# A change to a kernel

A Trainium2 kernel in raw Bass. Each change is traced through the code before it is run; then its result is given, and at the end why.

## The inputs

From the reference program:

~~~python
kernel_name = 'mk_vit_tower_d1_tok_img768_r4_e5d518'
~~~

The reference program's inputs, by name, type and shape:

~~~text
x: float32 [16, 2, 128, 128]
L0_tok_proj_w: float32 [192, 512]
L0_tok_proj_b: float32 [192]
L0_tok_pos_emb: float32 [1, 64, 192]
L0_attn_in_proj_w: float32 [768, 192]
L0_attn_conv_w: float32 [384, 1, 4]
L0_attn_conv_b: float32 [384]
L0_attn_x_proj_w: float32 [80, 384]
L0_attn_dt_proj_w: float32 [384, 48]
L0_attn_dt_proj_b: float32 [384]
L0_attn_A_log: float32 [384, 16]
L0_attn_D: float32 [384]
L0_attn_out_proj_w: float32 [192, 384]
L0_attn_alpha: float32 [384]
L0_attn_feature_gating: float32 [384]
L0_ffn_gate_w: float32 [8, 192]
L0_ffn_w1: float32 [8, 512, 192]
L0_ffn_w2: float32 [8, 192, 512]
L0_ffn_w3: float32 [8, 512, 192]
L0_ffn_ws1: float32 [512, 192]
L0_ffn_ws2: float32 [192, 512]
L0_ffn_ws3: float32 [512, 192]
~~~

## The kernel

This version passes the check below. Parts that the changes do not touch are left out, as marked.

~~~python
import numpy as np
import concourse.bass as bass
import concourse.mybir as mybir
from concourse.alu_op_type import AluOpType as ALU
from contextlib import ExitStack
F32 = mybir.dt.float32
F32R = mybir.dt.float32r
I32 = mybir.dt.int32
U32 = mybir.dt.uint32
ACT = mybir.ActivationFunctionType
AX = mybir.AxisListType
B, C_IN, IMG, PATCH = 16, 2, 128, 16
S = (IMG // PATCH) ** 2
D = 192
DA, DB = 128, D - 128
PD = C_IN * PATCH * PATCH
PK = PD // 128
T = B * S
TT = T // 128
G = 2
GT = T // G
GB = B // G
TPG = TT // G
I = 384
IC = I // 128
N = 16
R = 48
K = 4
NQ = 4
Q = N // NQ
E = 8
HID = 512
HC = HID // 128
SLOT_TILES = 2 * T // 128 + E
TILES = TT + SLOT_TILES
ROW = 2 * DA + 4
FIRST_EXPERT, WEIGHT, TOKEN = 2 * DA, 2 * DA + 1, 2 * DA + 3
EPS = 1e-5
PARAMS = K + 1 + 1 + N + 1 + 1 + 1
P_CW, P_CB, P_DTB, P_A, P_D, P_ALPHA, P_FG = 0, K, K + 1, K + 2, K + 2 + N, K + 3 + N, K + 4 + N
def program(nc, xT_d, projT_d, projb_d, pos_d, inT_d, par_d, xpT_d, dtT_d, outT_d, gateT_d, w13T_d, w2T_d, out_d):
    ctx = ExitStack()
    with ctx:
        def sb(name, shape, dt=F32):
            return ctx.enter_context(nc.sbuf_tensor(name, shape, dt))
        def sem(name):
            return ctx.enter_context(nc.semaphore(name))
        bc_d = nc.dram_tensor("bc_scratch", [2, G * N, GT], F32).ap()
        rows_d = nc.dram_tensor("rows_scratch", [SLOT_TILES * 128, ROW], F32).ap()
        sum_d = nc.dram_tensor("sum_scratch", [T + 128, D], F32).ap()
        STAGE = 3
        front_at = -(-nc.sbuf_base // 32) * 32
        sb("front_memory", [128, 3584])
        at = [front_at]
        def place(name, shape, dt=F32):
            size = -(-4 * int(np.prod(shape[1:])) // 32) * 32
            t = nc.alloc_sbuf_tensor_at(name, shape, dt, offset=at[0])
            at[0] += size
            return t
        projT = place("projT", [128, PK, D])
        inTa = place("inTa", [DA, 2 * I])
# ... lines 62 to 67 left out
        at[0] = front_at
# ... lines 69 to 72 left out
        at[0] = scan_at
# ... lines 74 to 80 left out
        at[0] = scan_at
        w13 = place("w13", [128, E + 1, 3, 2 * HID], F32R)
# ... lines 83 to 92 left out
        before = sb("before", [128, 128])
# ... lines 94 to 128 left out
        info = sb("info", [128, SLOT_TILES, ROW - 2 * DA])
        chosen = sb("chosen", [128, 2, SLOT_TILES])
        weight = sb("weight", [128, SLOT_TILES])
        token = sb("token", [128, SLOT_TILES], I32)
        token_r = sb("token_r", [128, 2], I32)
        xs = sb("xs", [128, 2, 2 * DA])
# ... lines 135 to 137 left out
        at[0] = sg_at
        sa = place("sa", [128, 2, HID])
        hm = place("hm", [128, 2, HID])
        hT = place("hT", [128, 2, HC, 128])
        assert at[0] <= sg_at + 4 * G * IC * GT
        xT = bc[:, :, :, :, :].rearrange("p a b q t -> p (a b q t)")[:, 0:PK * T].rearrange("p (k t) -> p k t", k=PK)
        hp = decays[:, :, :].rearrange("p r n -> p (r n)")[:, 0:G * IC * GB * (S + K - 1)].rearrange(
            "p (g i b s) -> p g i b s", g=G, i=IC, b=GB)
        zeros = states[:, 0, 0:4 * ROW].rearrange("p (s d) -> p s d", s=4)
        ps = ctx.enter_context(nc.psum_tensor("ps", [128, 8, 512], F32))
        def decay(r):
            return decays[:, r, :].rearrange("p (n b s) -> p n b s", n=NQ, b=GB)
        def state(r):
            return states[:, r, :]
        ld_x = [sem(f"ld_x{g}") for g in range(G)]
        ld_proj = sem("ld_proj")
        ld_par = sem("ld_par")
        ld_mid = sem("ld_mid")
        ld_w2 = sem("ld_w2")
        raw_ld = [sem(f"raw_ld{r}") for r in range(STAGE)]
        high_ok = sem("high_ok")
        low_ok = [sem(f"low_ok{half}") for half in range(2)]
        ident_ok = sem("ident_ok")
        pool_c = sem("pool_c")
        dve_c = sem("dve_c")
        act_c = sem("act_c")
        consts_ok = sem("consts_ok")
        patch_mm = sem("patch_mm")
        h0_ok = sem("h0_ok")
        aggr_ok = sem("aggr_ok")
        rstd_ok = sem("rstd_ok")
# ... lines 169 to 190 left out
        state_free = sem("state_free")
# ... lines 192 to 199 left out
        zero_st = sem("zero_st")
# ... lines 201 to 208 left out
        scat_st = sem("scat_st")
# ... lines 210 to 226 left out
        spare_st = sem("spare_st")
        sum_st = sem("sum_st")
        out_st = sem("out_st")
        STEPS = Q * IC
        YBANK = (4, 1)
        OBANK = (0, 7)
        rows_v = rows_d.rearrange("(s p) d -> s p d", p=128)
        sum_v = sum_d.rearrange("(s p) d -> s p d", p=128)
        HALVES = [(e, half) for e in range(E + 1) for half in range(2)]
        FIRST = 4
        FIRST_LATE = 0
        BEFORE_SCATTER = 8
        def halves_at(s):
            first = FIRST + 2 * (s - FIRST_LATE)
            return range(max(first, FIRST), min(first + 2, len(HALVES)))
        def high_part(act, v):
            e, half = HALVES[v]
            act.wait_ge(raw_ld[v % STAGE], raw_count(v))
            act.activation(w13[:, e, 2 * half, :], raw[:, v % STAGE, :], ACT.Copy).then_inc(high_ok, 1)
        def raw_count(v):
            return 16 * sum(1 + HALVES[x][1] for x in range(v % STAGE, v + 1, STAGE))
        def low_part(eng, v):
            e, half = HALVES[v]
            eng.wait_ge(high_ok, v + 1)
            wait(eng, low_ok[half], v // 2)
            rows = slice(DB * half, 128)
            eng.tensor_tensor(w13[rows, e, 1 + half, :], raw[rows, v % STAGE, :],
                              w13[rows, e, 2 * half, :].bitcast(F32), ALU.subtract).then_inc(low_ok[half], 1)
        def wait(eng, signal, count):
            if not isinstance(count, int) or count > 0:
                eng.wait_ge(signal, count)
        block = ctx.enter_context(nc.Block())
        def stage_loop(eng, parts, between=None):
            def step(s, r, ends):
                for lag, part in parts:
                    if not ends or 0 <= s + lag < TILES:
                        part(s + lag, (r + lag) % 2)
            for s in range(-2, TT + 4):
                if between:
                    between(s)
                step(s, s % 2, True)
            with eng.Fori(0, (TILES - TT - 6) // 2) as j:
                for r in range(2):
                    step(j * 2 + (r + TT + 4), r, False)
            for s in range(TILES - 2, TILES + 1):
                step(s, s % 2, True)
        @block.sync
        def _(sp):
            xT_v = xT_d.rearrange("(k p) t -> p k t", p=128)
            sp.dma_start(xT[:, :, 0:GT], xT_v[:, :, 0:GT]).then_inc(ld_x[0], 16)
            sp.dma_start(xT[:, :, GT:T], xT_v[:, :, GT:T]).then_inc(ld_x[1], 16)
            def load_half(v):
                e, half = HALVES[v]
                old = v - STAGE
                wait(sp, low_ok[old % 2], old // 2 + 1)
                if half == 0:
                    sp.dma_start(raw[:, v % STAGE, :], w13T_d[e, 0:DA, :]).then_inc(raw_ld[v % STAGE], 16)
                else:
                    for rows in (slice(0, DB), slice(DB, 128)):
                        sp.dma_start(raw[rows, v % STAGE, :], w13T_d[e, DA:D, :]).then_inc(raw_ld[v % STAGE], 16)
            def load_quad(z, r):
                for b in range(2):
                    sp.dma_start(bc[:, r, b, :, :],
                                 bc_d[b].rearrange("(z q) t -> z q t", q=NQ)[z].partition_broadcast(128)
                                 ).then_inc(bc_ld[r], 16)
            for g in range(G):
                sp.wait_ge(ssm_ok, g + 1)
                for b in range(2):
                    sp.dma_start(bc_d[b, g * N:(g + 1) * N, :],
                                 ssm[R + b * N:R + (b + 1) * N, g, :]).then_inc(bc_st[g], 16)
                if g == 0:
                    sp.wait_ge(patch_mm, TT)
                    sp.wait_ge(bc_st[0], 32)
                    for r in range(2):
                        load_quad(r, r)
            for e in range(E + 1):
                sp.dma_start(w2[:, e, :].rearrange("p (c d) -> p c d", c=HC),
                             w2T_d[e].rearrange("(c p) d -> p c d", p=128)).then_inc(ld_w2, 16)
            sp.wait_ge(dt_lin, IC * G)
            for v in range(STAGE):
                load_half(v)
            sp.wait_ge(bc_st[1], 32)
            with sp.Fori(0, G * Q // 2 - 1) as zz:
                for r in range(2):
                    sp.wait_ge(cs_ok, zz * (2 * IC) + IC * (r + 1))
                    load_quad(zz * 2 + (r + 2), r)
            for v in range(STAGE, halves_at(FIRST_LATE).stop):
                load_half(v)
            def load_rows(n, r):
                wait(sp, xs_tr, n - 1)
                sp.dma_start(xs[:, r, :], rows_v[n][:, 0:2 * DA]).then_inc(xs_ld[r], 16)
            def store_shared(n):
                sp.wait_ge(ysb_ok, n + 1)
                sp.dma_start(sum_v[n], ysb[:, n % 2, :]).then_inc(y_st[n % 2], 16)
            EARLY = TT // 2 + 1
            for n in range(EARLY):
                for v in halves_at(n + FIRST_LATE + 1):
                    load_half(v)
                store_shared(n)
            for v in range(halves_at(EARLY + FIRST_LATE).stop, len(HALVES)):
                load_half(v)
            sp.wait_ge(scat_st, 16 * 2 * TT)
            for n in range(2):
                load_rows(n, n)
            sp.dma_start(info[:, :, :], rows_v[:, :, 2 * DA:].rearrange("s p d -> p s d")).then_inc(info_ld, 16)
            for n in range(EARLY, TT - 1):
                store_shared(n)
            for n in range(2, 4):
                load_rows(n, n % 2)
            store_shared(TT - 1)
            with sp.Fori(0, SLOT_TILES // 2 - 2) as j:
                for r in range(2):
                    load_rows(j * 2 + (r + 4), r)
            sp.wait_ge(sum_st, 16 * SLOT_TILES)
            sp.dma_start(out_d, sum_d[0:T, :]).then_inc(out_st, 16)
            sp.wait_ge(out_st, 16)
        def inverse_deviation(pool, chain, n):
            pool.wait_ge(aggr_ok, n + 1)
            sl = slice(TPG * (n % G), TPG * (n % G) + TPG)
            chain(pool.tensor_scalar(veps[:, sl], mv[:, sl, 1], EPS, 1.0, ALU.add, ALU.mult))
            pool.tensor_tensor(rstd[:, sl], veps[:, sl], neghalf[:, :], ALU.pow).then_inc(rstd_ok, 1)
        def scan_inputs(pool, g):
            with pool.Fori(0, Q // 2) as jj:
                for r in range(2):
                    pool.wait_ge(bc_ld[r], 32 * (Q // 2) * g + 32 + jj * 32)
                    for i in range(IC):
                        n = r * IC + i
                        pool.wait_ge(state_free, STEPS * g + n + 1 + jj * (2 * IC))
                        pool.tensor_tensor(
                            state(n % 3).rearrange("p (n t) -> p n t", n=NQ),
                            u[:, g, i, :].unsqueeze(1).to_broadcast([128, NQ, GT]),
                            bc[:, r, 0, :, :], ALU.mult).then_inc(dbu_ok, 1)
        @block.gpsimd
        def _(pool):
            link = [0]
            def chain(ins):
                link[0] += 1
                ins.then_inc(pool_c, 1)
                pool.wait_ge(pool_c, link[0])
# ... lines 366 to 372 left out
            pool.memset(ones[:, :], 1.0).then_inc(consts_ok, 1)
            pool.iota(iota_i[:, :], pattern=[[1, SLOT_TILES]], base=0, channel_multiplier=0).then_inc(consts_ok, 1)
            chain(pool.iota(token_i[:, :], pattern=[[128, TT + 1]], base=0, channel_multiplier=1))
            pool.tensor_copy(xn[:, :, TOKEN], token_i[:, 0:TT]).then_inc(ids_ok, 1)
            chain(pool.memset(zeros[:, :, :], 0.0))
            pool.tensor_copy(zeros[:, :, TOKEN], token_i[:, TT:TT + 1].to_broadcast([128, 4])).then_inc(zero_ok, 1)
            pool.wait_ge(ident_ok, 2)
            for g in range(G):
                inverse_deviation(pool, chain, g)
            pool.wait_ge(zero_st, 16 * (SLOT_TILES // 4))
            pool.wait_ge(spare_st, 16)
            pool.sem_inc(state_free, 3)
            for g in range(G):
                for i in range(IC):
                    pool.wait_ge(dt_ok, IC * g + i + 1)
                    pool.tensor_tensor(u[:, g, i, :], dt[:, g, i, :], h[:, g, i, :], ALU.mult).then_inc(u_ok, 1)
                pool.wait_ge(u_ok, IC * (g + 1))
                scan_inputs(pool, g)
            for v in range(FIRST):
                wait(pool, low_ok[(v - 1) % 2], (v + 1) // 2)
                low_part(pool, v)
            pool.wait_ge(low_ok[1], FIRST // 2)
            for g in range(G):
                inverse_deviation(pool, chain, G + g)
            for v in range(FIRST, BEFORE_SCATTER, 2):
                low_part(pool, v)
            pool.wait_ge(pos_ok, 1)
            for t in range(TT):
                for k in range(2):
                    pool.indirect_dma_start(
                        out=rows_d, out_offset=bass.IndirectOffsetOnAxis(ap=pos_i[:, k, t:t + 1], axis=0),
                        in_=xn[:, t, :], in_offset=None).then_inc(scat_st, 16)
            def add_result(n, s, r):
                pool.tensor_copy(token_r[:, r:r + 1], token[:, n]).then_inc(token_ok, 1)
                pool.wait_ge(ysb_ok, s + 1)
                wait(pool, sum_st, s * 16 + 16 * -TT)
                pool.wait_ge(token_ok, s + (1 - TT))
                pool.sem_inc(add_start, 1)
                pool.indirect_dma_start(
                    out=sum_d, out_offset=bass.IndirectOffsetOnAxis(ap=token_r[:, r:r + 1], axis=0),
                    in_=ysb[:, r, :], in_offset=None, compute_op=ALU.add).then_inc(sum_st, 16)
            pool.wait_ge(slots_ok, 1)
            for r in range(2):
                pool.wait_ge(y_st[r], 16 * TT // 2)
            for n in range(2):
                add_result(slice(n, n + 1), n + TT, n)
            with pool.Fori(1, SLOT_TILES // 2) as j:
                for r in range(2):
                    add_result(bass.ds(j * 2 + r, 1), j * 2 + (r + TT), r)
        def transposed_to_sbuf(act, n):
            g = n % G
            act.wait_ge(xn_tr, n + 1)
            bank, end = (2, DB) if n < G else (4, 128)
            act.activation(xnT[:, 0, g * GT:(g + 1) * GT], ps[:, bank, :], ACT.Copy).then_inc(xnT_ok, 1)
            act.activation(xnT[0:end, 1, g * GT:(g + 1) * GT], ps[0:end, bank + 1, :], ACT.Copy).then_inc(xnT_ok, 1)
            if n >= G:
                act.wait_ge(xnT_ok, 2 * (n + 1))
        @block.scalar
        def _(act):
            link = [0]
            def chain(ins):
                link[0] += 1
                ins.then_inc(act_c, 1)
                act.wait_ge(act_c, link[0])
            act.dma_start(projT[:, :, :], projT_d.rearrange("(k p) d -> p k d", p=128)).then_inc(ld_proj, 16)
            act.dma_start(projb[:, :], projb_d.partition_broadcast(128)).then_inc(ld_proj, 16)
            for half in range(2):
                act.dma_start(posb[half * S:(half + 1) * S, :], pos_d).then_inc(ld_proj, 16)
            act.dma_start(inTa[:, :], inT_d[0:DA, :]).then_inc(ld_par, 16)
            act.dma_start(inTb[:, :], inT_d[DA:D, :]).then_inc(ld_par, 16)
            act.dma_start(par[:, :, :], par_d.rearrange("(i p) n -> p i n", p=128)).then_inc(ld_par, 16)
            act.dma_start(xpT[:, :, :], xpT_d.rearrange("(i p) n -> p i n", p=128)).then_inc(ld_mid, 16)
            act.dma_start(dtT[:, :], dtT_d).then_inc(ld_mid, 16)
            act.dma_start(outT[:, :, :], outT_d.rearrange("(i p) n -> p i n", p=128)).then_inc(ld_mid, 16)
            act.dma_start(gateTa[:, :], gateT_d[0:DA, :]).then_inc(ld_mid, 16)
            act.dma_start(gateTb[:, :], gateT_d[DA:D, :]).then_inc(ld_mid, 16)
            act.wait_ge(zero_ok, 1)
            for z in range(0, SLOT_TILES, 4):
                act.dma_start(rows_v[z:z + 4].rearrange("s p d -> p s d"), zeros[:, :, :]).then_inc(zero_st, 16)
            act.dma_start(sum_v[TT], zeros[:, 0, 0:D]).then_inc(spare_st, 16)
            def conv_silu(g):
                act.wait_ge(conv_ok, g + 1)
                act.activation(h[:, g, :, :], u[:, g, :, :], ACT.Silu).then_inc(h_ok, 1)
            act.wait_ge(pads_ok, 1)
            for g in range(G):
                transposed_to_sbuf(act, g)
                for m in range(2 * IC):
                    n = 2 * IC * g + m
# ... lines 461 to 485 left out
            for g in range(G):
                act.wait_ge(dt_ok, IC * (g + 1))
                with act.Fori(0, Q // 2) as jj:
                    for n in range(2 * IC):
                        r, i = n // IC, n % IC
                        act.wait_ge(decay_free, STEPS * g + n + 1 + jj * (2 * IC))
                        for q in range(NQ):
                            last = act.activation(
                                decay(n % 2)[:, q, :, 1:],
                                dt[:, g, i, :].rearrange("p (b s) -> p b s", b=GB)[:, :, 1:], ACT.Exp,
                                scale=negA[:, i, :].rearrange("p (j r q) -> p j r q", r=2, q=NQ)[:, jj, r, q:q + 1])
                        last.then_inc(decay_ok, 1)
            act.wait_ge(u_ok, IC * G)
            act.wait_ge(decay_ok, G * STEPS)
            act.wait_ge(state_free, STEPS + 3 + 1)
            for v in range(FIRST):
                high_part(act, v)
            transposed_to_sbuf(act, G)
            def x_high(s, r):
                wait(act, up_c, s - 1)
                if isinstance(s, int) and s < TT:
                    source = xnT[:, :, 128 * s:128 * (s + 1)]
                else:
                    act.wait_ge(xs_tr, s + (1 - TT))
                    source = ps[:, 4, 0:256].rearrange("p (k n) -> p k n", k=2)
                act.activation(xs_high[:, r, :, :], source, ACT.Copy).then_inc(x_high_ok, 1)
            def silu(s, r):
                act.wait_ge(up_a, s + 1)
                wait(act, hm_ok, s - 1)
                act.activation(sa[:, r, :], ps[:, r, :], ACT.Silu).then_inc(sa_ok, 1)
            def h_copy(s, r):
                act.wait_ge(hm_tr, s + 1)
                act.activation(hT[:, r, :, :], ps[:, 5, :].rearrange("p (c n) -> p c n", c=HC),
                               ACT.Copy).then_inc(hT_ok, 1)
            def between(s):
                if s == FIRST_LATE:
                    act.wait_ge(state_free, G * STEPS + 3)
                if s == 0:
                    transposed_to_sbuf(act, G + 1)
                    act.wait_ge(lmax_ok, 1)
                    act.activation(sc[:, :, :], lg[:, :, :], ACT.Exp).then_inc(lexp_ok, 1)
                for v in halves_at(s):
                    high_part(act, v)
            stage_loop(act, [(1, silu), (2, x_high), (0, h_copy)], between)
        @block.vector
        def _(dve):
            link = [0]
            def chain(ins):
                link[0] += 1
                ins.then_inc(dve_c, 1)
                dve.wait_ge(dve_c, link[0])
            def layer_norm(n):
                tiles = range(TPG * (n % G), TPG * (n % G) + TPG)
                for t in tiles:
                    last = dve.bn_stats(stats[:, t, :], h0[:, t, :])
                chain(last)
                for t in tiles:
                    last = dve.bn_aggr(mv[:, t, :], stats[:, t, :])
                last.then_inc(aggr_ok, 1)
            def normed(n):
                dve.wait_ge(rstd_ok, n + 1)
                for t in range(TPG * (n % G), TPG * (n % G) + TPG):
                    if n >= G:
                        dve.tensor_scalar(xn[:, t, D:2 * DA], h0[:, t, DA:], mv[:, t, 0:1], rstd[:, t:t + 1],
                                          ALU.subtract, ALU.mult)
                    dve.tensor_scalar(xn[:, t, 0:D], h0[:, t, :], mv[:, t, 0:1], rstd[:, t:t + 1],
                                      ALU.subtract, ALU.mult).then_inc(xn_ok, 1)
            dve.memset(hp[:, :, :, :, 0:K - 1].rearrange("p g i b s -> p (g i b) s"), 0.0).then_inc(pads_ok, 1)
            dve.wait_ge(ld_proj, 64)
# ... lines 555 to 568 left out
            def scan_coefficients(g):
                dve.wait_ge(xp_mm, g + 1)
                dve.tensor_copy(ssm[:, g, :], ps[0:R + 2 * N, 0, :]).then_inc(ssm_ok, 1)
# ... lines 572 to 593 left out
            for g in range(G):
                for i in range(IC):
# ... lines 596 to 598 left out
                    end = dt[:, g, i, S - 1::S]
                    dve.tensor_scalar(end, end, par[:, i, P_ALPHA:P_ALPHA + 1], None, ALU.mult).then_inc(dt_ok, 1)
            dve.wait_ge(expA_ok, 1)
            dve.tensor_scalar(negA[:, :, :], negA[:, :, :], -1.0, None, ALU.mult).then_inc(negA_ok, 1)
# ... lines 603 to 616 left out
            for g in range(G):
                dve.wait_ge(state_free, STEPS * (g + 1) + 3)
                for i in range(IC):
                    dve.tensor_tensor(sg[:, g, i, :], ps[:, YBANK[g] + i, :], sg[:, g, i, :], ALU.mult).then_inc(yevac, 1)
                dve.wait_ge(yevac, IC * (g + 1))
                for i in range(IC):
                    end = sg[:, g, i, S - 1::S]
                    dve.tensor_scalar(end, end, par[:, i, P_FG:P_FG + 1], None, ALU.mult).then_inc(y_ok, 1)
            dve.wait_ge(xn_tr, G)
            for g in range(G):
# ... lines 627 to 633 left out
            def over_e(ap):
                return ap.unsqueeze(2).to_broadcast([128, TT, E])
            def second_rows():
                normed(G + 1)
            def shifted_logits():
                dve.wait_ge(lg_mm, G)
                chain(dve.tensor_copy(lg[:, :, :], ps[:, 7, 0:TT * E].rearrange("p (t e) -> p t e", t=TT)))
                chain(dve.tensor_reduce(red[:, 0, :], lg[:, :, :], AX.X, ALU.max))
                dve.tensor_tensor(lg[:, :, :], lg[:, :, :], over_e(red[:, 0, :]), ALU.subtract).then_inc(lmax_ok, 1)
            def top_two():
                dve.wait_ge(lexp_ok, 1)
                chain(dve.tensor_reduce(red[:, 1, :], sc[:, :, :], AX.X, ALU.add))
                chain(dve.reciprocal(red[:, 1, :], red[:, 1, :]))
                chain(dve.tensor_tensor(sc[:, :, :], sc[:, :, :], over_e(red[:, 1, :]), ALU.mult))
                for t in range(TT):
                    last = dve.max(m8[:, t, :], sc[:, t, :])
                chain(last)
                for t in range(TT):
                    last = dve.max_index(ix[:, t, :], m8[:, t, :], sc[:, t, :])
                chain(last)
            def one_hots():
                for k in range(2):
                    last = dve.tensor_copy(ixf[:, k, :], ix[:, :, k])
# ... lines 657 to 663 left out
                for t in range(TT):
# ... lines 665 to 667 left out
                    else:
                        ins.then_inc(mcum_ok, 1)
            def token_weights():
                chain(dve.tensor_tensor(red[:, 2, :], m8[:, :, 0], m8[:, :, 1], ALU.add))
                chain(dve.tensor_scalar(red[:, 2, :], red[:, 2, :], 1e-20, None, ALU.add))
                chain(dve.reciprocal(red[:, 2, :], red[:, 2, :]))
                dve.wait_ge(ids_ok, 1)
                dve.tensor_copy(xn[:, :, FIRST_EXPERT], ixf[:, 0, :])
                for k in range(2):
                    last = dve.tensor_tensor(xn[:, :, WEIGHT + k], m8[:, :, k], red[:, 2, :], ALU.mult)
                chain(last)
            def tile_counts():
                dve.wait_ge(rank_mm, 1)
                dve.tensor_copy(rank[:, :, :], ps[:, 4, 0:TT * E].rearrange("p (t e) -> p t e", t=TT))
                chain(dve.tensor_copy(cnt[:, :], ps[:, 4, TT * E:(TT + 1) * E]))
                gt_v = gt[:, :].rearrange("p (e k) -> p e k", k=TT)
                chain(dve.tensor_tensor(gt_v, cnt[:, :].unsqueeze(2).to_broadcast([128, E, TT]),
                                        steps[:, :].unsqueeze(1).to_broadcast([128, E, TT]), ALU.is_gt))
                chain(dve.tensor_reduce(ntile[:, :], gt_v, AX.X, ALU.add))
                chain(dve.tensor_tensor_scan(tend[:, :], ones[:, 0:E], ntile[:, :], 0.0, ALU.mult, ALU.add))
                chain(dve.tensor_tensor(base[:, :], tend[:, :], ntile[:, :], ALU.subtract))
            def slots():
                chain(dve.tensor_scalar(base[:, :], base[:, :], 128.0, None, ALU.mult))
                chain(dve.tensor_tensor(rank[:, :, :], rank[:, :, :],
                                        base[:, :].unsqueeze(1).to_broadcast([128, TT, E]), ALU.add))
                for k in range(2):
                    last = dve.tensor_tensor(hot[:, k, :, :], hot[:, k, :, :], rank[:, :, :], ALU.mult)
                chain(last)
                chain(dve.tensor_reduce(posf[:, :, :], hot[:, :, :, :], AX.X, ALU.add))
                dve.tensor_copy(pos_i[:, :, :], posf[:, :, :]).then_inc(pos_ok, 1)
            def tile_experts():
                chain(dve.tensor_tensor(tcmp[:, :, :], iota[:, :].unsqueeze(2).to_broadcast([128, SLOT_TILES, E]),
                                        tend[:, :].unsqueeze(1).to_broadcast([128, SLOT_TILES, E]), ALU.is_ge))
                chain(dve.tensor_reduce(tef[:, :], tcmp[:, :, :], AX.X, ALU.add))
                chain(dve.tensor_scalar(tef[:, :], tef[:, :], float(E - 1), None, ALU.min))
                dve.tensor_copy(te[:, :], tef[:, :]).then_inc(te_ok, 1)
            def slot_weights():
                dve.wait_ge(info_ld, 16)
                dve.tensor_copy(token[:, :], info[:, :, TOKEN - 2 * DA])
# ... lines 707 to 716 left out
            def x_low(s, r):
                dve.wait_ge(x_high_ok, s + 1)
                if isinstance(s, int) and s < TT:
                    source = xnT[:, :, 128 * s:128 * (s + 1)]
                else:
                    source = ps[:, 4, 0:256].rearrange("p (k n) -> p k n", k=2)
                dve.tensor_tensor(xs_low[:, r, :, :], source, xs_high[:, r, :, :].bitcast(F32),
                                  ALU.subtract).then_inc(x_low_ok, 1)
            def gated(s, r):
                dve.wait_ge(up_c, s + 1)
                dve.wait_ge(sa_ok, s + 1)
                dve.tensor_tensor(hm[:, r, :], ps[:, 2 + r, :], sa[:, r, :], ALU.mult).then_inc(hm_ok, 1)
            def result(s, r):
                dve.wait_ge(down_mm, s + 1)
                if isinstance(s, int) and s < TT:
                    wait(dve, y_st[r], 16 * (s // 2))
                    dve.tensor_tensor(ysb[:, r, :], ps[:, 6 + r, 0:D], h0[:, s, :], ALU.add).then_inc(ysb_ok, 1)
                    return
                if not isinstance(s, int) or s >= TT + 2:
                    dve.wait_ge(sum_st, s * 16 + -16 * (TT + 1))
                n = slice(s - TT, s - TT + 1) if isinstance(s, int) else bass.ds(s + -TT, 1)
                dve.tensor_tensor(ysb[:, r, :], ps[:, 6 + r, 0:D], weight[:, n].to_broadcast([128, D]),
                                  ALU.mult).then_inc(ysb_ok, 1)
            def between(s):
                for stage in {-1: (second_rows,), 0: (shifted_logits, top_two), 1: (one_hots,), 2: (token_weights, tile_counts),
                              3: (slots,), 4: (tile_experts,), TT + 1: (slot_weights,)}.get(s, ()):
                    stage()
                for v in halves_at(s):
                    if v % 2 or v >= BEFORE_SCATTER:
                        low_part(dve, v)
            stage_loop(dve, [(1, gated), (2, x_low), (-1, result)], between)
        @block.tensor
        def _(pe):
            def transposes(n):
                g = n % G
                pe.wait_ge(xn_ok, TPG * (n + 1))
                if n:
                    pe.wait_ge(xnT_ok, 2 * n)
                bank, end = (2, DB) if n < G else (4, 128)
                for q in range(TPG):
                    t = TPG * g + q
                    pe.transpose(ps[:, bank, 128 * q:128 * (q + 1)], xn[:, t, 0:DA], ident[:, :])
                    last = pe.transpose(ps[0:end, bank + 1, 128 * q:128 * (q + 1)], xn[:, t, DA:DA + end], ident[:, :])
                last.then_inc(xn_tr, 1)
            pe.wait_ge(ld_proj, 64)
# ... lines 762 to 771 left out
            for g in range(G):
# ... lines 773 to 776 left out
                for m in range(2 * IC):
# ... lines 778 to 782 left out
                    pe.matmul(ps[:, 4 + n % 4, :], inTb[:, 128 * m:128 * (m + 1)], xnT[0:DB, 1, GT * g:GT * (g + 1)],
                              start=False, stop=True).then_inc(in_mm, 1)
            pe.wait_ge(ld_mid, 80)
            pe.wait_ge(h0_ok, TT)
# ... lines 787 to 799 left out
            for g in range(G):
                pe.wait_ge(*((hidden_ok, 2 * IC * G), (dt_lin, IC * G))[g])
                for i in range(IC):
                    pe.matmul(ps[:, YBANK[g] + i, :], diagD[:, i, :], h[:, g, i, :], start=True, stop=True)
                with pe.Fori(0, Q // 2) as jj:
                    for n in range(2 * IC):
                        pe.wait_ge(cs_ok, STEPS * g + n + 1 + jj * (2 * IC))
                        for q in range(NQ):
                            last = pe.matmul(ps[:, YBANK[g] + n % IC, :], ident[:, :], state(n % 3)[:, q * GT:(q + 1) * GT],
                                             start=False, stop=True, skip_group_check=True)
                        last.then_inc(state_free, 1)
            for t in range(TT):
                g, q = t // TPG, t % TPG
                if q == 0:
                    pe.wait_ge(y_ok, IC * (g + 1))
                if t >= 2:
                    pe.wait_ge(h1_ok, t - 1)
                for i in range(IC):
                    last = pe.matmul(ps[:, OBANK[t % 2], 0:D], sg[:, g, i, 128 * q:128 * (q + 1)], outT[:, i, :],
                                     start=(i == 0), stop=(i == IC - 1))
                last.then_inc(op_mm, 1)
            pe.wait_ge(h1_ok, TT)
            def rows_and_logits(g):
                transposes(G + g)
                pe.wait_ge(xnT_ok, 2 * (G + g + 1))
                for t in range(TPG * g, TPG * (g + 1)):
                    o = ps[:, 7, t * E:(t + 1) * E]
                    pe.matmul(o, xnT[:, 0, 128 * t:128 * (t + 1)], gateTa[:, :], start=True, stop=False)
                    last = pe.matmul(o, xnT[0:DB, 1, 128 * t:128 * (t + 1)], gateTb[:, :], start=False, stop=True)
                last.then_inc(lg_mm, 1)
            def x_transposes(s, r):
                if isinstance(s, int) and s < TT:
                    return
                pe.wait_ge(xs_ld[r], s * 8 + (16 - 8 * r - 8 * TT))
                pe.wait_ge(x_low_ok, s)
                pe.transpose(ps[:, 4, 0:128], xs[:, r, 0:DA], ident[:, :])
                pe.transpose(ps[:, 4, 128:256], xs[:, r, DA:], ident[:, :]).then_inc(xs_tr, 1)
            def expert(weights, s):
                if isinstance(s, int) and s < TT:
                    return weights[:, 0]
                n = slice(s - TT, s - TT + 1) if isinstance(s, int) else bass.ds(s + -TT, 1)
                return weights[:, 1:E + 1][:, pe.value_load(te[0:1, n], min_val=0, max_val=E - 1)]
            def up(s, r):
                we = expert(w13, s)
                pe.wait_ge(x_low_ok, s + 1)
                wait(pe, hm_ok, s - 1)
                high, low = xs_high[:, r, :, :], xs_low[:, r, :, :]
                for c, done in ((0, up_a), (1, up_c)):
                    o = ps[:, 2 * c + r, :]
                    wh, wl, ends = (we[:, k, c * HID:(c + 1) * HID] for k in range(3))
                    pe.matmul(o, high[:, 0, :], wh, start=True, stop=False)
                    pe.matmul(o, high[:, 0, :], wl, start=False, stop=False)
                    pe.matmul(o, low[:, 0, :], wh, start=False, stop=False)
                    pe.matmul(o, low[:, 0, :], wl, start=False, stop=False)
                    pe.matmul(o, high[:, 1, :], ends, start=False, stop=False)
                    pe.matmul(o, low[:, 1, :], ends, start=False, stop=True).then_inc(done, 1)
            def h_transposes(s, r):
                pe.wait_ge(hm_ok, s + 1)
                wait(pe, hT_ok, s)
                for c in range(HC):
                    last = pe.transpose(ps[:, 5, 128 * c:128 * (c + 1)], hm[:, r, 128 * c:128 * (c + 1)], ident[:, :])
                last.then_inc(hm_tr, 1)
            def down(s, r):
                we = expert(w2, s)
                pe.wait_ge(hT_ok, s + 1)
                wait(pe, ysb_ok, s - 1)
                for c in range(HC):
                    last = pe.matmul(ps[:, 6 + r, 0:D], hT[:, r, c, :], we[:, c * D:(c + 1) * D],
                                     start=(c == 0), stop=(c == HC - 1))
                last.then_inc(down_mm, 1)
            def between(s):
                if s == -2:
                    rows_and_logits(0)
                    pe.wait_ge(ld_w2, 16 * (E + 1))
                    for half in range(2):
                        pe.wait_ge(low_ok[half], 1)
                if s == 0:
                    rows_and_logits(1)
                if s == 2:
                    pe.wait_ge(mcum_ok, 1)
                    pe.wait_ge(consts_ok, 3)
                    o = ps[:, 4, 0:(TT + 1) * E]
                    pe.matmul(o, ones[:, :], mcum[:, :, :].rearrange("p t e -> p (t e)"), start=True, stop=True)
                    pe.matmul(o[:, 0:TT * E], before[:, :], msum[:, :, :].rearrange("p t e -> p (t e)"),
                              start=False, stop=True, skip_group_check=True).then_inc(rank_mm, 1)
                if s == TT - 1:
                    pe.wait_ge(te_ok, 1)
                    for half in range(2):
                        pe.wait_ge(low_ok[half], E + 1)
            stage_loop(pe, [(1, up), (2, x_transposes), (0, h_transposes), (-1, down)], between)
_ARRAYS = ("xT", "projT", "projb", "pos", "inT", "params", "xpT", "dtT", "outT", "gateT", "w13T", "w2T")
def kernel(x, L0_tok_proj_w, L0_tok_proj_b, L0_tok_pos_emb, L0_attn_in_proj_w, L0_attn_conv_w, L0_attn_conv_b,
           L0_attn_x_proj_w, L0_attn_dt_proj_w, L0_attn_dt_proj_b, L0_attn_A_log, L0_attn_D, L0_attn_out_proj_w,
           L0_attn_alpha, L0_attn_feature_gating, L0_ffn_gate_w, L0_ffn_w1, L0_ffn_w2, L0_ffn_w3,
           L0_ffn_ws1, L0_ffn_ws2, L0_ffn_ws3):
    import concourse.bacc as bacc
    from concourse.bass_utils import run_bass_kernel_spmd
    a = np.asarray
    col = lambda v: a(v).reshape(I, 1)
    side = IMG // PATCH
    w1 = np.concatenate([a(L0_ffn_ws1)[None], a(L0_ffn_w1)]).transpose(0, 2, 1)
    w3 = np.concatenate([a(L0_ffn_ws3)[None], a(L0_ffn_w3)]).transpose(0, 2, 1)
    laid = {
        "xT": (a(x).reshape(B, C_IN, side, PATCH, side, PATCH).transpose(0, 1, 2, 4, 3, 5)
               .reshape(T, PD).T),
        "projT": a(L0_tok_proj_w).T,
        "projb": a(L0_tok_proj_b),
        "pos": a(L0_tok_pos_emb)[0],
        "inT": a(L0_attn_in_proj_w).T,
        "params": np.concatenate([a(L0_attn_conv_w)[:, 0], col(L0_attn_conv_b), col(L0_attn_dt_proj_b),
                                  a(L0_attn_A_log), col(L0_attn_D), col(L0_attn_alpha),
                                  col(L0_attn_feature_gating)], axis=1),
        "xpT": a(L0_attn_x_proj_w).T,
        "dtT": a(L0_attn_dt_proj_w).T,
        "outT": a(L0_attn_out_proj_w).T,
        "gateT": a(L0_ffn_gate_w).T,
        "w13T": np.concatenate([w1, w3], axis=2),
        "w2T": np.concatenate([a(L0_ffn_ws2)[None], a(L0_ffn_w2)]).transpose(0, 2, 1),
    }
    laid = {n: np.ascontiguousarray(v) for n, v in laid.items()}
    nc = bacc.Bacc("TRN2", target_bir_lowering=False, num_devices=1)
    args = [nc.dram_tensor("in_" + n, laid[n].shape, F32, kind="ExternalInput").ap() for n in _ARRAYS]
    out = nc.dram_tensor("out", (T, D), F32, kind="ExternalOutput").ap()
    program(nc, *args, out)
    r = run_bass_kernel_spmd(nc, [{"in_" + n: v for n, v in laid.items()}], core_ids=[0])
    return r.results[0]["out"].reshape(B, S, D)
~~~

## The check

Each version is built for the chip and then run in the instruction-level simulator with its race detector on. The run must end, and the outputs must be finite and agree with the reference within bounds. A version can fail by a data race, a semaphore race, a deadlock, NaN or inf, wrong values, a read of memory that it has not written, or a refusal by the build. The simulator fills memory that was never written with NaN and refuses most reads of bytes that still belong to an earlier tile.

## Change 1, to the kernel above

~~~diff
--- before.py
+++ after.py
@@ -31,7 +31,7 @@
 E = 8
 HID = 512
 HC = HID // 128
-SLOT_TILES = 2 * T // 128 + E
+SLOT_TILES = (2 * T + E * 127) // 128
 TILES = TT + SLOT_TILES
 ROW = 2 * DA + 4
 FIRST_EXPERT, WEIGHT, TOKEN = 2 * DA, 2 * DA + 1, 2 * DA + 3
@@ -156,7 +156,7 @@
         ld_w2 = sem("ld_w2")
         raw_ld = [sem(f"raw_ld{r}") for r in range(STAGE)]
         high_ok = sem("high_ok")
-        low_ok = [sem(f"low_ok{half}") for half in range(2)]
+        low_ok = sem("low_ok")
         ident_ok = sem("ident_ok")
         pool_c = sem("pool_c")
         dve_c = sem("dve_c")
@@ -233,12 +233,10 @@
         rows_v = rows_d.rearrange("(s p) d -> s p d", p=128)
         sum_v = sum_d.rearrange("(s p) d -> s p d", p=128)
         HALVES = [(e, half) for e in range(E + 1) for half in range(2)]
-        FIRST = 4
-        FIRST_LATE = 0
-        BEFORE_SCATTER = 8
-        def halves_at(s):
-            first = FIRST + 2 * (s - FIRST_LATE)
-            return range(max(first, FIRST), min(first + 2, len(HALVES)))
+        IN_H_DT, IN_U, BEFORE_SCATTER = 4, 6, 8
+        def late_halves(s):
+            first = BEFORE_SCATTER + 2 * (s - 2)
+            return range(max(first, BEFORE_SCATTER), min(first + 2, len(HALVES)))
         def high_part(act, v):
             e, half = HALVES[v]
             act.wait_ge(raw_ld[v % STAGE], raw_count(v))
@@ -248,26 +246,28 @@
         def low_part(eng, v):
             e, half = HALVES[v]
             eng.wait_ge(high_ok, v + 1)
-            wait(eng, low_ok[half], v // 2)
+            wait(eng, low_ok, v)
             rows = slice(DB * half, 128)
             eng.tensor_tensor(w13[rows, e, 1 + half, :], raw[rows, v % STAGE, :],
-                              w13[rows, e, 2 * half, :].bitcast(F32), ALU.subtract).then_inc(low_ok[half], 1)
+                              w13[rows, e, 2 * half, :].bitcast(F32), ALU.subtract).then_inc(low_ok, 1)
         def wait(eng, signal, count):
             if not isinstance(count, int) or count > 0:
                 eng.wait_ge(signal, count)
         block = ctx.enter_context(nc.Block())
+        LOOP_START = TT + 5
+        assert (TILES - 2 - LOOP_START) % 2 == 0
         def stage_loop(eng, parts, between=None):
             def step(s, r, ends):
                 for lag, part in parts:
                     if not ends or 0 <= s + lag < TILES:
                         part(s + lag, (r + lag) % 2)
-            for s in range(-2, TT + 4):
+            for s in range(-2, LOOP_START):
                 if between:
                     between(s)
                 step(s, s % 2, True)
-            with eng.Fori(0, (TILES - TT - 6) // 2) as j:
-                for r in range(2):
-                    step(j * 2 + (r + TT + 4), r, False)
+            with eng.Fori(0, (TILES - 2 - LOOP_START) // 2) as j:
+                for s in range(LOOP_START, LOOP_START + 2):
+                    step(j * 2 + s, s % 2, False)
             for s in range(TILES - 2, TILES + 1):
                 step(s, s % 2, True)
         @block.sync
@@ -277,8 +277,7 @@
             sp.dma_start(xT[:, :, GT:T], xT_v[:, :, GT:T]).then_inc(ld_x[1], 16)
             def load_half(v):
                 e, half = HALVES[v]
-                old = v - STAGE
-                wait(sp, low_ok[old % 2], old // 2 + 1)
+                wait(sp, low_ok, v - STAGE + 1)
                 if half == 0:
                     sp.dma_start(raw[:, v % STAGE, :], w13T_d[e, 0:DA, :]).then_inc(raw_ld[v % STAGE], 16)
                 else:
@@ -310,7 +309,7 @@
                 for r in range(2):
                     sp.wait_ge(cs_ok, zz * (2 * IC) + IC * (r + 1))
                     load_quad(zz * 2 + (r + 2), r)
-            for v in range(STAGE, halves_at(FIRST_LATE).stop):
+            for v in range(STAGE, BEFORE_SCATTER + STAGE):
                 load_half(v)
             def load_rows(n, r):
                 wait(sp, xs_tr, n - 1)
@@ -320,11 +319,10 @@
                 sp.dma_start(sum_v[n], ysb[:, n % 2, :]).then_inc(y_st[n % 2], 16)
             EARLY = TT // 2 + 1
             for n in range(EARLY):
-                for v in halves_at(n + FIRST_LATE + 1):
-                    load_half(v)
+                for v in late_halves(n + 1):
+                    if v + STAGE < len(HALVES):
+                        load_half(v + STAGE)
                 store_shared(n)
-            for v in range(halves_at(EARLY + FIRST_LATE).stop, len(HALVES)):
-                load_half(v)
             sp.wait_ge(scat_st, 16 * 2 * TT)
             for n in range(2):
                 load_rows(n, n)
@@ -334,9 +332,10 @@
             for n in range(2, 4):
                 load_rows(n, n % 2)
             store_shared(TT - 1)
-            with sp.Fori(0, SLOT_TILES // 2 - 2) as j:
-                for r in range(2):
-                    load_rows(j * 2 + (r + 4), r)
+            load_rows(4, 0)
+            with sp.Fori(0, (SLOT_TILES - 5) // 2) as j:
+                for n in range(5, 7):
+                    load_rows(j * 2 + n, n % 2)
             sp.wait_ge(sum_st, 16 * SLOT_TILES)
             sp.dma_start(out_d, sum_d[0:T, :]).then_inc(out_st, 16)
             sp.wait_ge(out_st, 16)
@@ -379,7 +378,7 @@
             pool.wait_ge(ident_ok, 2)
             for g in range(G):
                 inverse_deviation(pool, chain, g)
-            pool.wait_ge(zero_st, 16 * (SLOT_TILES // 4))
+            pool.wait_ge(zero_st, 16 * -(-SLOT_TILES // 4))
             pool.wait_ge(spare_st, 16)
             pool.sem_inc(state_free, 3)
             for g in range(G):
@@ -388,13 +387,12 @@
                     pool.tensor_tensor(u[:, g, i, :], dt[:, g, i, :], h[:, g, i, :], ALU.mult).then_inc(u_ok, 1)
                 pool.wait_ge(u_ok, IC * (g + 1))
                 scan_inputs(pool, g)
-            for v in range(FIRST):
-                wait(pool, low_ok[(v - 1) % 2], (v + 1) // 2)
+            for v in range(IN_U):
                 low_part(pool, v)
-            pool.wait_ge(low_ok[1], FIRST // 2)
+            pool.wait_ge(low_ok, IN_U)
             for g in range(G):
                 inverse_deviation(pool, chain, G + g)
-            for v in range(FIRST, BEFORE_SCATTER, 2):
+            for v in range(IN_U, BEFORE_SCATTER):
                 low_part(pool, v)
             pool.wait_ge(pos_ok, 1)
             for t in range(TT):
@@ -414,11 +412,10 @@
             pool.wait_ge(slots_ok, 1)
             for r in range(2):
                 pool.wait_ge(y_st[r], 16 * TT // 2)
-            for n in range(2):
-                add_result(slice(n, n + 1), n + TT, n)
-            with pool.Fori(1, SLOT_TILES // 2) as j:
-                for r in range(2):
-                    add_result(bass.ds(j * 2 + r, 1), j * 2 + (r + TT), r)
+            add_result(slice(0, 1), TT, 0)
+            with pool.Fori(0, SLOT_TILES // 2) as j:
+                for n in range(1, 3):
+                    add_result(bass.ds(j * 2 + n, 1), j * 2 + (n + TT), n % 2)
         def transposed_to_sbuf(act, n):
             g = n % G
             act.wait_ge(xn_tr, n + 1)
@@ -448,7 +445,8 @@
             act.dma_start(gateTb[:, :], gateT_d[DA:D, :]).then_inc(ld_mid, 16)
             act.wait_ge(zero_ok, 1)
             for z in range(0, SLOT_TILES, 4):
-                act.dma_start(rows_v[z:z + 4].rearrange("s p d -> p s d"), zeros[:, :, :]).then_inc(zero_st, 16)
+                end = min(z + 4, SLOT_TILES)
+                act.dma_start(rows_v[z:end].rearrange("s p d -> p s d"), zeros[:, 0:end - z, :]).then_inc(zero_st, 16)
             act.dma_start(sum_v[TT], zeros[:, 0, 0:D]).then_inc(spare_st, 16)
             def conv_silu(g):
                 act.wait_ge(conv_ok, g + 1)
@@ -498,7 +496,10 @@
             act.wait_ge(u_ok, IC * G)
             act.wait_ge(decay_ok, G * STEPS)
             act.wait_ge(state_free, STEPS + 3 + 1)
-            for v in range(FIRST):
+            for v in range(IN_H_DT):
+                high_part(act, v)
+            act.wait_ge(state_free, G * STEPS + 3)
+            for v in range(IN_H_DT, IN_U):
                 high_part(act, v)
             transposed_to_sbuf(act, G)
             def x_high(s, r):
@@ -518,13 +519,14 @@
                 act.activation(hT[:, r, :, :], ps[:, 5, :].rearrange("p (c n) -> p c n", c=HC),
                                ACT.Copy).then_inc(hT_ok, 1)
             def between(s):
-                if s == FIRST_LATE:
-                    act.wait_ge(state_free, G * STEPS + 3)
+                if s == -1:
+                    for v in range(IN_U, BEFORE_SCATTER):
+                        high_part(act, v)
+                    transposed_to_sbuf(act, G + 1)
                 if s == 0:
-                    transposed_to_sbuf(act, G + 1)
                     act.wait_ge(lmax_ok, 1)
                     act.activation(sc[:, :, :], lg[:, :, :], ACT.Exp).then_inc(lexp_ok, 1)
-                for v in halves_at(s):
+                for v in late_halves(s):
                     high_part(act, v)
             stage_loop(act, [(1, silu), (2, x_high), (0, h_copy)], between)
         @block.vector
@@ -738,12 +740,11 @@
                 dve.tensor_tensor(ysb[:, r, :], ps[:, 6 + r, 0:D], weight[:, n].to_broadcast([128, D]),
                                   ALU.mult).then_inc(ysb_ok, 1)
             def between(s):
-                for stage in {-1: (second_rows,), 0: (shifted_logits, top_two), 1: (one_hots,), 2: (token_weights, tile_counts),
-                              3: (slots,), 4: (tile_experts,), TT + 1: (slot_weights,)}.get(s, ()):
+                for stage in {-1: (second_rows,), 0: (shifted_logits, top_two, one_hots),
+                              1: (token_weights, tile_counts, slots), 2: (tile_experts,), TT + 1: (slot_weights,)}.get(s, ()):
                     stage()
-                for v in halves_at(s):
-                    if v % 2 or v >= BEFORE_SCATTER:
-                        low_part(dve, v)
+                for v in late_halves(s):
+                    low_part(dve, v)
             stage_loop(dve, [(1, gated), (2, x_low), (-1, result)], between)
         @block.tensor
         def _(pe):
@@ -819,8 +820,7 @@
                                      start=(i == 0), stop=(i == IC - 1))
                 last.then_inc(op_mm, 1)
             pe.wait_ge(h1_ok, TT)
-            def rows_and_logits(g):
-                transposes(G + g)
+            def logits(g):
                 pe.wait_ge(xnT_ok, 2 * (G + g + 1))
                 for t in range(TPG * g, TPG * (g + 1)):
                     o = ps[:, 7, t * E:(t + 1) * E]
@@ -869,13 +869,14 @@
                 last.then_inc(down_mm, 1)
             def between(s):
                 if s == -2:
-                    rows_and_logits(0)
+                    transposes(G)
+                    logits(0)
+                    transposes(G + 1)
                     pe.wait_ge(ld_w2, 16 * (E + 1))
-                    for half in range(2):
-                        pe.wait_ge(low_ok[half], 1)
+                    pe.wait_ge(low_ok, 2)
                 if s == 0:
-                    rows_and_logits(1)
-                if s == 2:
+                    logits(1)
+                if s == 1:
                     pe.wait_ge(mcum_ok, 1)
                     pe.wait_ge(consts_ok, 3)
                     o = ps[:, 4, 0:(TT + 1) * E]
@@ -884,8 +885,7 @@
                               start=False, stop=True, skip_group_check=True).then_inc(rank_mm, 1)
                 if s == TT - 1:
                     pe.wait_ge(te_ok, 1)
-                    for half in range(2):
-                        pe.wait_ge(low_ok[half], E + 1)
+                    pe.wait_ge(low_ok, len(HALVES))
             stage_loop(pe, [(1, up), (2, x_transposes), (0, h_transposes), (-1, down)], between)
 _ARRAYS = ("xT", "projT", "projb", "pos", "inT", "params", "xpT", "dtT", "outT", "gateT", "w13T", "w2T")
 def kernel(x, L0_tok_proj_w, L0_tok_proj_b, L0_tok_pos_emb, L0_attn_in_proj_w, L0_attn_conv_w, L0_attn_conv_b,
~~~

### Trace

1. Hunks in order.
- `SLOT_TILES` goes from 24 to (2048+1016)//128 = 23, and `TILES` from 32 to 31. `rows_d`, `info`, `chosen`, `weight`, `token` shrink.
- The `low_ok` pair becomes one semaphore.
- `halves_at` becomes `late_halves`, with `IN_H_DT, IN_U, BEFORE_SCATTER = 4, 6, 8`.
- `low_part` waits `low_ok` >= v.
- `stage_loop` gets `LOOP_START` = 13 and new parity.
- SP: waits in `load_half`, the range of early loads, the EARLY loop, `load_rows(4, 0)` and its loop.
- Pool: `zero_st` count, low halves 0..7, the `add_result` loop.
- ACT: a short last zero store, high halves 4,5 earlier, 6,7 and `transposed_to_sbuf(act, G + 1)` at s=-1, the rest by `late_halves`.
- DVE: routing stages move to s=0,1,2; all halves >= 8 are its own.
- PE: `transposes(G + 1)` at s=-2, `logits(1)` at 0, rank matmul (bank 4) at 1, `low_ok` waits.

2. Can 23 tiles hold every row? Each expert uses ceil(cnt/128) tiles and the counts sum to 2048. The sum of ceilings is at most floor((2048+8*127)/128) = 23. The highest slot is therefore 23*128-1 = 2943, inside `rows_d` of 2944 rows. It closes on that bound.

3. Zero stores: z = 0,4,...,20 gives six DMAs; the last has end 23 and moves `zeros[:, 0:3, :]` into three slots, shapes alike. The wait is 16 * -(-23 // 4) = 96 = 6*16. Closed.

4. `stage_loop`: static s = -2..12, then Fori(0, (31-2-13)//2 = 8) covers 13..28, then 29,30,31. No step is missing. In the loop the largest tile is 28+2 = 30 < 31. Parity: s=13 passes r=1, so x_transposes(15) has r=(1+2)%2=1 and waits `xs_ld[1]` >= 15*8+16-8-64 = 64, the fourth odd load (slots 1,3,5,7). Result(12) has r=0, matching 12. At s=31 only down(30) and result(30) run.

5. `load_rows`: 0,1; 2,3; 4; then nine trips of 5,6 up to 21,22. That is 23 loads, slot n%2. Each waits `xs_tr` >= n-1, so the previous load of the slot (n-2) has been transposed. Could `load_rows(4, 0)`, after `store_shared(7)`, hold anything up? It waits `xs_tr` >= 3, which comes from tile 10 at PE step 8, and needs only load 2. Tile 11 needs load 3. Neither depends on load 4.

6. `add_result`: n=0, then eleven trips of 1,2 to 21,22; 23 adds. For n=1, s=9: `sum_st` >= 9*16-128 = 16, one add complete. `token_r[:, r]` is rewritten for n before that add's own wait, but at n-1 the wait `sum_st` >= 16*(n-1) already covered add n-2, the last reader of that column. The final SP wait, 16*23, matches.

7. Is one `low_ok` raised by two engines a semaphore race? `wait(eng, low_ok, v)` precedes half v. Pool raises 0..7 in order, and DVE half 8 waits for 8. Increment v+1 cannot precede increment v, so any value k means halves 0..k-1. `load_half(v)` waits v-2, meaning half v-3 is finished with the same raw slot. PE waits 2 for expert 0 and 18 for all. Closed.

8. Memory under the early high halves. One expert of `w13` is 3*1024*4 = 12288 bytes. The placements are left out; `h`, `dt` and `u` as used are G*IC*GT*4 = 12288 bytes each, and the constants name h/dt for halves 0..3 and u for 4,5. Halves 4,5 now follow `act.wait_ge(state_free, G * STEPS + 3)`. That value needs every scan matmul, hence every `cs_ok` and every `dbu_ok`, so the reads of `u`, bc, decays and states are over. Whatever the placement within the scan memory, the full wait covers halves 4 and later; halves 0..3 keep their former waits.

9. Deadlock around the start. Pool low 0..5 needs high 0..5. High 4 needs raw load 4, which waits `low_ok` >= 2; high 5 waits for load 5, `low_ok` >= 3. SP issues 3..10 after its quad loop, and load 10 waits `low_ok` >= 8. Low 6,7 need high 6,7 in ACT between(-1), after `transposed_to_sbuf(act, G)`. That needs `normed(G)`, which needs `rstd_ok` from Pool after `low_ok` >= 6. Those six need only ACT work that precedes the transposed copy. No cycle.

10. Does PE waiting in between(-2) for `transposes(G + 1)` form a cycle? It waits `xn_ok` >= 16 and `xnT_ok` >= 6. The latter comes from ACT's copy of G. The former comes from DVE `second_rows` at between(-1), preceded by x_low(0), which needs x_high(0) from ACT step -2. x_high(0) reads the first half of `xnT` and needs no later PE work. Pool supplies the fourth `rstd_ok` before low 6. ACT at -1 runs high 6,7 (loads wait `low_ok` 4,5), then copies G+1. PE then reaches up(0) with x_low_ok 1 and `low_ok` 2. It closes.

11. PSUM. Transposes G+1 overwrite banks 4,5 after `xnT_ok` >= 6. h_transposes(0) reuses bank 5 at s=0, and the rank matmul bank 4 at s=1; is ACT's read of them over? `logits(1)` in between(0) waits `xnT_ok` >= 8 first, so yes. Logits stay in bank 7; down(1) uses bank 7 at s=2, after `hm_ok` >= 2, which DVE raises after its chained copy of bank 7 at between(0). Bank 4 is next written by tile 8 at s=6 after `x_low_ok` >= 8, later than the rank copies at DVE between(1). up(0) and up(1) use banks 0..3 only.

12. Moved routing. DVE between(0) waits `lg_mm` 2, then `lexp_ok`; ACT's exp waits only `lmax_ok`. `one_hots` (partly left out) follows a chained `max_index` and raises `mcum_ok`. PE between(1) comes after step 0, which needs x_low_ok 2 and hm_ok 1, both from DVE step -1. So `rank_mm` arrives while DVE waits in between(1). PE up(2) at step 1 needs x_low_ok 3, from DVE step 0. No cycle. Scatter reads `xn` after `pos_ok`; its rows are also ordered by `xn_ok` 16, PE, `lg_mm`, DVE. The columns 256..258 that `token_weights` writes lie outside the transposed 0:256.

13. Late halves: s=2 gives 8,9; s=3 10,11; up to s=6 16,17; s<2 is empty. SP n=1 loads 11,12 (waits 9,10), n=2 13,14, n=3 15,16 (waits 13,14), n=4 17 (wait 15). DVE between(3) needs 11, loaded after store(0), which needs DVE step 1. Between(5) needs 15, loaded at n=3 after store(2) (DVE step 3) and after half 12 (between(4)). Load 16 at n=3 waits for half 13, also between(4). Half 17 at s=6 needs n=4, after store(3) (step 4) and half 14 (between(5)). Each is earlier than its need.

14. SP then waits `scat_st` 256; Pool scatters after `pos_ok` from between(1), independent of SP. Tile 7 at DVE step 8 waits `y_st[1]` >= 48, that is stores 1,3,5; store 5 is issued before `load_rows(2)`. PE x_transposes(9) at step 7 uses load 1. `slot_weights` is partly left out, is still placed at TT+1, and its printed `info_ld` wait is met by the 23-slot load.

15. Weighed: no fault found. The riskiest change is the reordering of transposes G+1 and the rank matmul on banks 4,5, closed by `pe.wait_ge(xnT_ok, 2 * (G + g + 1))` in `logits(1)`. Next comes the shared `low_ok`, closed by `wait(eng, low_ok, v)`. What remains is an unseen line relying on a moved stage. The forecast is a pass.

Verdict before the run: it passes the check (chance of passing: 88 in 100).

### Result

The version failed with a data race.

~~~text
RaceCondition: Serialization hazard (Pool instruction with Q7 core 0 reading SBUF partitions 64-79 then Pool instruction with Q7 core 4 reading SBUF partitions 64-79): the earlier instruction is Pool instruction #62 and engine Pool is only synchronized with Pool instructions through #61 when the current instruction issues; two Q7 cores both reading, or both writing, the same 16 SBUF partitions at the same time can corrupt data and hang the Pool engine (seen on trn2 hardware). Make the Pool engine wait for the earlier instruction's completion before it issues the current one.
Earlier instruction:
I-388 :  PL TensorTensor wait:S[low_ok]>=7 out=[dt.float32r@w13_63_set+1780736:[[27648, 64], [1, 1024]]] in=[dt.float32@raw_56_set+197632:[[3072, 64], [1, 1024]], dt.float32@w13_63_set+1780736:[[27648, 64], [1, 1024]]] op=AluOpType.subtract  update:S[low_ok]++1
Current instruction:
I-392 :  PL DMACopy out=[dt.float32@rows_scratch_set:[[260, 2944], [1, 260]]] in=[dt.float32@xn_set:[[2080, 128], [1, 260]], dt.int32@pos_i_set:[[16, 128], [1, 1]], R[Pool_last_index_390]] queue=qPoolDynamic mode=Copy oob_is_err=True cce_op=AluOpType.bypass single_packet=False ant_dge_precooked=False  update:S[scat_st]+=16
~~~

## Trying a fix

The message pairs Pool #62, `low_part(pool, 7)` with its wait `low_ok` >= 7, and the scatter DMA that reads `xn`. Half 7 is odd, so its rows are 64 to 127 and its Q7 core 0 reads partitions 64-79. In the 128-partition scatter core 4 reads them. Before half 7 Pool waits for 7 increments, which cover half 6 (#61); after it only `pos_ok` is waited for, and DVE raises that without waiting for half 7. The change set this off: `range(FIRST, BEFORE_SCATTER, 2)` gave Pool the full-height halves 4 and 6, while `range(IN_U, BEFORE_SCATTER)` gives it 6 and 7. Pool has to wait for half 7 itself, `low_ok` >= 8, before the first scatter. The earlier group, ending in half 5, already has `pool.wait_ge(low_ok, IN_U)`.

~~~diff
--- before.py
+++ after.py
@@ -395,4 +395,5 @@
             for v in range(IN_U, BEFORE_SCATTER):
                 low_part(pool, v)
+            pool.wait_ge(low_ok, BEFORE_SCATTER)
             pool.wait_ge(pos_ok, 1)
             for t in range(TT):
~~~

The eighth increment of `low_ok` is that of half 7, so Pool #62 has completed before any scatter issues. DVE raises the ninth only after waiting for 8, so the count stays ordered. Half 7 needs ACT's high half at s=-1 and raw load 7, neither of which needs a scatter, so no cycle arises. The remaining risk is a second fault in the moved routing or the shorter loops that the first one hid; none shows in the printed lines. Chance of passing: 88 in 100.

The patched version passed the check.

The run confirms that one added wait, `pool.wait_ge(low_ok, BEFORE_SCATTER)`, ends the failure and that the check finds no second fault behind it; the patched version was not run on a chip. The patch cures the fault. It gives up only an overlap of half 7 with the issue of the first scatter, and leaves the rest of the change in place. Handing half 7 back to DVE would also remove this pair of Pool instructions, at the cost of the new split; that was not run.

## Why change 1 failed

The rule comes from the message: two Q7 cores must not both read, or both write, the same 16 SBUF partitions at once. Before the change, DVE took halves 5 and 7, Pool's last two halves started at partition 0, and Pool's earlier odd halves were each followed by a wait for their completion.

A chip is exposed too: the message reports corruption and Pool hangs on trn2, and the Trainium skill's GPSIMD Engine Reference says consecutive Pool instructions are no barrier between cores. This version on a chip: not run.

The trace in hindsight. No step examined the boundary from Pool's half 7 to the scatter. Step 7 followed "`wait(eng, low_ok, v)` precedes half v" and closed the semaphore, but that wait only orders each half after its predecessor; on Pool no wait for half 7 stood before the scatter. Step 12 looked at the scatter only for its data: "Scatter reads `xn` after `pos_ok`". That the two Pool instructions share partitions, though no bytes, was not considered.

The wait `pool.wait_ge(low_ok, IN_U)` after halves 0 to 5 showed the pattern; the second group lacked its twin, which the patched version supplies.

The tile bound of step 2, the parities of step 4 and the load waits of step 13 hold. Step 15's "no fault found" falls, and with it the forecast of a pass.

To carry over. When a change alters which instructions Pool runs, or their order, count the Q7 cores from each operand's start partition. Where two different cores would both read, or both write, the same 16 SBUF partitions in two Pool instructions, a GpSimd-issued DMA included, check that Pool waits for the completion of the earlier one before it issues the later one, even where the two share no bytes.
